# A raw-engine DLRM tower: table gathers, per-sample Gram matrices folded into pair features, and a three-layer MLP pipelined over batch tiles

A Trainium2 kernel in raw Bass, reviewed for correctness before it was run.

## The reference

~~~python
import numpy as np
import jax
import jax.numpy as jnp
def _softmax(x, axis=-1):
    return jax.nn.softmax(x, axis=axis)
def _gelu(x):
    return jax.nn.gelu(x, approximate=True)
def _silu(x):
    return jax.nn.silu(x)
def _sigmoid(x):
    return jax.nn.sigmoid(x)
def _layernorm(x, axis=-1, eps=1e-05):
    m = jnp.mean(x, axis=axis, keepdims=True)
    v = jnp.var(x, axis=axis, keepdims=True)
    return (x - m) / jnp.sqrt(v + eps)
def _scatter_add(tgt, idx, src, axis=0):
    return tgt.at[idx].add(src)
def _segment_sum(src, seg, n):
    return jax.ops.segment_sum(src, seg, n)
kernel_name = 'mk_dlrm_tower_d1_rec_r8_55f27a'
def setup_inputs(seed: int=0):
    np.random.seed(seed)
    _w = jnp.asarray
    def _rec_inputs():
        import jax
        import jax.numpy as jnp
        _tk = jax.random.key(seed)
        ids = jnp.stack([jax.random.randint(jax.random.fold_in(_tk, 200 + f), (2048,), 0, v, jnp.int32) for f, v in enumerate([1000, 1000, 12500, 1000, 1250, 125000, 1250, 12500, 1000, 1250, 12500, 1000, 12500, 1000, 1250, 1000, 1250, 12500, 1000, 12500, 1000, 1250, 12500, 1250, 1000, 1000])], axis=1)
        tbl_0 = 0.05 * jax.random.normal(jax.random.fold_in(_tk, 500 + 0), (1000, 128), jnp.float32)
        tbl_1 = 0.05 * jax.random.normal(jax.random.fold_in(_tk, 500 + 1), (1000, 128), jnp.float32)
        tbl_2 = 0.05 * jax.random.normal(jax.random.fold_in(_tk, 500 + 2), (12500, 128), jnp.float32)
        tbl_3 = 0.05 * jax.random.normal(jax.random.fold_in(_tk, 500 + 3), (1000, 128), jnp.float32)
        tbl_4 = 0.05 * jax.random.normal(jax.random.fold_in(_tk, 500 + 4), (1250, 128), jnp.float32)
        tbl_5 = 0.05 * jax.random.normal(jax.random.fold_in(_tk, 500 + 5), (125000, 128), jnp.float32)
        tbl_6 = 0.05 * jax.random.normal(jax.random.fold_in(_tk, 500 + 6), (1250, 128), jnp.float32)
        tbl_7 = 0.05 * jax.random.normal(jax.random.fold_in(_tk, 500 + 7), (12500, 128), jnp.float32)
        tbl_8 = 0.05 * jax.random.normal(jax.random.fold_in(_tk, 500 + 8), (1000, 128), jnp.float32)
        tbl_9 = 0.05 * jax.random.normal(jax.random.fold_in(_tk, 500 + 9), (1250, 128), jnp.float32)
        tbl_10 = 0.05 * jax.random.normal(jax.random.fold_in(_tk, 500 + 10), (12500, 128), jnp.float32)
        tbl_11 = 0.05 * jax.random.normal(jax.random.fold_in(_tk, 500 + 11), (1000, 128), jnp.float32)
        tbl_12 = 0.05 * jax.random.normal(jax.random.fold_in(_tk, 500 + 12), (12500, 128), jnp.float32)
        tbl_13 = 0.05 * jax.random.normal(jax.random.fold_in(_tk, 500 + 13), (1000, 128), jnp.float32)
        tbl_14 = 0.05 * jax.random.normal(jax.random.fold_in(_tk, 500 + 14), (1250, 128), jnp.float32)
        tbl_15 = 0.05 * jax.random.normal(jax.random.fold_in(_tk, 500 + 15), (1000, 128), jnp.float32)
        tbl_16 = 0.05 * jax.random.normal(jax.random.fold_in(_tk, 500 + 16), (1250, 128), jnp.float32)
        tbl_17 = 0.05 * jax.random.normal(jax.random.fold_in(_tk, 500 + 17), (12500, 128), jnp.float32)
        tbl_18 = 0.05 * jax.random.normal(jax.random.fold_in(_tk, 500 + 18), (1000, 128), jnp.float32)
        tbl_19 = 0.05 * jax.random.normal(jax.random.fold_in(_tk, 500 + 19), (12500, 128), jnp.float32)
        tbl_20 = 0.05 * jax.random.normal(jax.random.fold_in(_tk, 500 + 20), (1000, 128), jnp.float32)
        tbl_21 = 0.05 * jax.random.normal(jax.random.fold_in(_tk, 500 + 21), (1250, 128), jnp.float32)
        tbl_22 = 0.05 * jax.random.normal(jax.random.fold_in(_tk, 500 + 22), (12500, 128), jnp.float32)
        tbl_23 = 0.05 * jax.random.normal(jax.random.fold_in(_tk, 500 + 23), (1250, 128), jnp.float32)
        tbl_24 = 0.05 * jax.random.normal(jax.random.fold_in(_tk, 500 + 24), (1000, 128), jnp.float32)
        tbl_25 = 0.05 * jax.random.normal(jax.random.fold_in(_tk, 500 + 25), (1000, 128), jnp.float32)
        _rk = jax.random.fold_in(_tk, 7)
        r_dense_proj = -0.000520686 + 1.00062 * jax.random.normal(jax.random.fold_in(_rk, 101), (2048, 128), jnp.float32)
        W_top1 = 0.0405887 * jax.random.normal(jax.random.fold_in(_tk, 801), (607, 512), jnp.float32)
        W_top2 = 0.0441942 * jax.random.normal(jax.random.fold_in(_tk, 802), (512, 256), jnp.float32)
        W_top3 = 0.0625 * jax.random.normal(jax.random.fold_in(_tk, 803), (256, 1), jnp.float32)
        b_top1 = jnp.zeros((512,), jnp.float32)
        b_top2 = jnp.zeros((256,), jnp.float32)
        return (r_dense_proj, ids, tbl_0, tbl_1, tbl_2, tbl_3, tbl_4, tbl_5, tbl_6, tbl_7, tbl_8, tbl_9, tbl_10, tbl_11, tbl_12, tbl_13, tbl_14, tbl_15, tbl_16, tbl_17, tbl_18, tbl_19, tbl_20, tbl_21, tbl_22, tbl_23, tbl_24, tbl_25, W_top1, b_top1, W_top2, b_top2, W_top3)
    r_dense_proj, ids, tbl_0, tbl_1, tbl_2, tbl_3, tbl_4, tbl_5, tbl_6, tbl_7, tbl_8, tbl_9, tbl_10, tbl_11, tbl_12, tbl_13, tbl_14, tbl_15, tbl_16, tbl_17, tbl_18, tbl_19, tbl_20, tbl_21, tbl_22, tbl_23, tbl_24, tbl_25, W_top1, b_top1, W_top2, b_top2, W_top3 = _rec_inputs()
    def _L0_rec_setup():
        import jax, jax.numpy as jnp
        import numpy as np
        key = jax.random.key(seed)
        k1, k2 = jax.random.split(key)
        B, N_SPARSE, D = (2048, 26, 128)
        dense_proj = jax.random.normal(k1, (B, D), dtype=jnp.float32)
        sparse_embs = jax.random.normal(k2, (B, N_SPARSE, D), dtype=jnp.float32)
        return {'dense_proj': dense_proj, 'sparse_embs': sparse_embs}
    _L0_rec_all = _L0_rec_setup()
    _L0_rec_in = {k: v for k, v in _L0_rec_all.items() if k in ()}
    del _L0_rec_all
    return {'r_dense_proj': r_dense_proj, 'ids': ids, 'tbl_0': tbl_0, 'tbl_1': tbl_1, 'tbl_2': tbl_2, 'tbl_3': tbl_3, 'tbl_4': tbl_4, 'tbl_5': tbl_5, 'tbl_6': tbl_6, 'tbl_7': tbl_7, 'tbl_8': tbl_8, 'tbl_9': tbl_9, 'tbl_10': tbl_10, 'tbl_11': tbl_11, 'tbl_12': tbl_12, 'tbl_13': tbl_13, 'tbl_14': tbl_14, 'tbl_15': tbl_15, 'tbl_16': tbl_16, 'tbl_17': tbl_17, 'tbl_18': tbl_18, 'tbl_19': tbl_19, 'tbl_20': tbl_20, 'tbl_21': tbl_21, 'tbl_22': tbl_22, 'tbl_23': tbl_23, 'tbl_24': tbl_24, 'tbl_25': tbl_25, 'W_top1': W_top1, 'b_top1': b_top1, 'W_top2': W_top2, 'b_top2': b_top2, 'W_top3': W_top3}
def reference(r_dense_proj, ids, tbl_0, tbl_1, tbl_2, tbl_3, tbl_4, tbl_5, tbl_6, tbl_7, tbl_8, tbl_9, tbl_10, tbl_11, tbl_12, tbl_13, tbl_14, tbl_15, tbl_16, tbl_17, tbl_18, tbl_19, tbl_20, tbl_21, tbl_22, tbl_23, tbl_24, tbl_25, W_top1, b_top1, W_top2, b_top2, W_top3):
    import jax
    import jax.numpy as jnp
    def _L0_rec_ref(dense_proj, sparse_embs):
        import jax, jax.numpy as jnp
        import numpy as np
        all_vecs = jnp.concatenate([dense_proj[:, None, :], sparse_embs], axis=1)
        n = all_vecs.shape[1]
        interactions = jnp.einsum('bnd,bmd->bnm', all_vecs, all_vecs)
        rows, cols = np.triu_indices(n, k=1)
        interact_flat = interactions[:, rows, cols]
        return jnp.concatenate([dense_proj, interact_flat], axis=1)
    e = jnp.stack([tbl_0[ids[:, 0]], tbl_1[ids[:, 1]], tbl_2[ids[:, 2]], tbl_3[ids[:, 3]], tbl_4[ids[:, 4]], tbl_5[ids[:, 5]], tbl_6[ids[:, 6]], tbl_7[ids[:, 7]], tbl_8[ids[:, 8]], tbl_9[ids[:, 9]], tbl_10[ids[:, 10]], tbl_11[ids[:, 11]], tbl_12[ids[:, 12]], tbl_13[ids[:, 13]], tbl_14[ids[:, 14]], tbl_15[ids[:, 15]], tbl_16[ids[:, 16]], tbl_17[ids[:, 17]], tbl_18[ids[:, 18]], tbl_19[ids[:, 19]], tbl_20[ids[:, 20]], tbl_21[ids[:, 21]], tbl_22[ids[:, 22]], tbl_23[ids[:, 23]], tbl_24[ids[:, 24]], tbl_25[ids[:, 25]]], axis=1)
    z = _L0_rec_ref(r_dense_proj, e)
    z = z.reshape(z.shape[0], -1)
    h = jnp.concatenate([z, r_dense_proj], axis=1)
    h = jnp.maximum(h @ W_top1 + b_top1, 0.0)
    h = jnp.maximum(h @ W_top2 + b_top2, 0.0)
    y = h @ W_top3
    return y
_drawn_inputs = setup_inputs
def setup_inputs(seed=0):
    import zlib
    import numpy as np
    out = dict(_drawn_inputs(seed))
    spreads = {'b_top1': (0.0, 0.1), 'b_top2': (0.0, 0.1)}
    factors = {}
    for name, (base, spread) in spreads.items():
        noise = np.random.default_rng([zlib.crc32(name.encode()), seed]).standard_normal(out[name].shape)
        drawn = base * np.exp(spread * noise) if base else spread * noise
        out[name] = jnp.asarray(drawn.astype(out[name].dtype))
    for name, factor in factors.items():
        out[name] = (out[name] * factor).astype(out[name].dtype)
    return out
~~~

## The kernel

A first version; none has passed the check yet.

The kernel computes the whole tower for 2048 samples in 16 tiles of 128, with hand-placed semaphores on all five engines. GpSimd gathers the 26 embedding rows. TensorE turns each vector so that D lies on partitions and forms a 27x26 Gram block per sample. VectorE turns the blocks back with 32x32 transposes and folds the upper triangle into 351 dense columns with one copy and one predicated copy. Rows of `W_top1` are permuted on the host to that order, both copies of the dense features share one summed weight, and `b_top1` rides on a row of ones. The MLP of tile t-1 is interleaved with the transposes of tile t.

~~~python
from contextlib import ExitStack
import numpy as np
import concourse.bass as bass
from concourse import mybir
F32 = mybir.dt.float32
I32 = mybir.dt.int32
ACT = mybir.ActivationFunctionType
ALU = mybir.AluOpType
P = 128
D = 128
TABLES = 26
VECS = TABLES + 1
ROW = 28
HALF = ROW // 2
FOLD = HALF - 1
QUAD = 32
PAIRS = VECS * (VECS - 1) // 2
CHUNKS = 3
CHUNK = PAIRS // CHUNKS
GROUP = 4
GROUPS = -(-VECS // GROUP)
DVE_GROUPS = (0, 2, 4, 6)
ACT_GROUPS = (1, 3, 5)
H1, H2 = 512, 256
def pair_rows():
    rows = []
    for i in range(FOLD):
        for p in range(VECS):
            a, b = (p, i + HALF) if p < i + HALF else (i, p - FOLD)
            rows.append(a * VECS - a * (a + 1) // 2 + b - a - 1)
    return np.array(rows)
def build(nc, dense, ids, tables, w1_dense, w1_pairs, b1, w2, b2, w3, fold_mask, identity, out):
    batch = dense.shape[0]
    tiles = batch // P
    assert tiles % 2 == 0 and tiles >= 4
    with ExitStack() as ctx:
        def sb(name, shape, dt=F32):
            return ctx.enter_context(nc.sbuf_tensor(name, shape, dt))
        def psum(name, shape):
            return ctx.enter_context(nc.psum_tensor(name, shape, F32))
        def sem(name):
            return ctx.enter_context(nc.semaphore(name))
        ids_sb = [sb(f"ids{j}", [P, TABLES], I32) for j in range(2)]
        vecs = [sb(f"vecs{j}", [P, VECS, D]) for j in range(2)]
        vecs_T = sb("vecs_T", [D, P, ROW])
        dense_T = [sb(f"dense_T{j}", [D, P]) for j in range(2)]
        gram_rows = sb("gram_rows", [P, 2, FOLD, QUAD])
        pair_rows_sb = sb("pair_rows_sb", [P, PAIRS])
        pairs_T = sb("pairs_T", [P, CHUNKS, P])
        h1_T = sb("h1_T", [P, H1 // P, P])
        h2_T = sb("h2_T", [P, H2 // P, P])
        y_row = sb("y_row", [1, batch])
        w1d = sb("w1d", [D, 2, H1])
        w1p = sb("w1p", [P, CHUNKS, H1])
        w2_sb = sb("w2_sb", [P, H1 // P, H2])
        b2_sb = sb("b2_sb", [P, H2 // P])
        w3_sb = sb("w3_sb", [P, H2 // P])
        ident = sb("ident", [P, P])
        mask = sb("mask", [P, FOLD, FOLD], I32)
        vec_dve = [psum(f"vec_dve{j}", [P, GROUP, P]) for j in range(2)]
        vec_act = [psum(f"vec_act{j}", [P, GROUP, P]) for j in range(2)]
        gram = psum("gram", [P, QUAD, QUAD])
        small = psum("small", [P, 512])
        hid1 = psum("hid1", [P, H1 // P, P])
        pairs_ps = small[:, 0:CHUNKS * P].rearrange("p (c b) -> p c b", c=CHUNKS)
        hid2 = small[:, 0:H2].rearrange("p (c b) -> p c b", c=H2 // P)
        y_ps = small[0:1, CHUNKS * P:CHUNKS * P + P]
        ids_in = [sem(f"ids_in{j}") for j in range(2)]
        dense_in = [sem(f"dense_in{j}") for j in range(2)]
        gathered = [sem(f"gathered{j}") for j in range(2)]
        gather_begun, fold_begun = sem("gather_begun"), sem("fold_begun")
        ident_in, weights_in, mask_in = sem("ident_in"), sem("weights_in"), sem("mask_in")
        dve_set, w1d_summed = sem("dve_set"), sem("w1d_summed")
        turned_dve, turned_act = sem("turned_dve"), sem("turned_act")
        copied_dve, copied_act = sem("copied_dve"), sem("copied_act")
        gram_ready, gram_turned = sem("gram_ready"), sem("gram_turned")
        half_copied, folded = sem("half_copied"), sem("folded")
        pairs_ready, pairs_copied = sem("pairs_ready"), sem("pairs_copied")
        h1_ready, h1_copied = sem("h1_ready"), sem("h1_copied")
        h2_ready, h2_copied = sem("h2_ready"), sem("h2_copied")
        y_ready, y_copied, y_out = sem("y_ready"), sem("y_copied"), sem("y_out")
        def at(n):
            return bass.ds(n * P, P)
        with nc.Block() as block:
            @block.sync
            def _(sp):
                def load(t, j, first):
                    if not first:
                        sp.wait_ge(turned_dve, 4 * (t - 1))
                    sp.dma_start(ids_sb[j][:, :], ids[at(t), :]).then_inc(ids_in[j], 16)
                    sp.dma_start(vecs[j][:, 0, :], dense[at(t), :]).then_inc(dense_in[j], 16)
                load(0, 0, True)
                load(1, 1, True)
                sp.dma_start(ident[:, :], identity).then_inc(ident_in, 16)
                sp.dma_start(mask[:, :, :].rearrange("p i q -> p (i q)"), fold_mask).then_inc(mask_in, 16)
                sp.dma_start(w1d[:, :, :], w1_dense.rearrange("(c k) n -> k c n", k=D)).then_inc(weights_in, 16)
                sp.dma_start(w1p[0:CHUNK, :, :], w1_pairs.rearrange("(c k) n -> k c n", k=CHUNK)).then_inc(weights_in, 16)
                sp.dma_start(w1p[CHUNK:CHUNK + 1, 0, :], b1).then_inc(weights_in, 16)
                sp.dma_start(w2_sb[:, :, :], w2.rearrange("(c k) n -> k c n", k=P)).then_inc(weights_in, 16)
                sp.dma_start(b2_sb[:, :], b2).then_inc(weights_in, 16)
                sp.dma_start(w3_sb[:, :], w3).then_inc(weights_in, 16)
                with sp.Fori(1, tiles // 2) as r:
                    load(2 * r, 0, False)
                    load(2 * r + 1, 1, False)
                sp.wait_ge(y_copied, tiles)
                sp.dma_start(out, y_row[0:1, :]).then_inc(y_out, 16)
                sp.wait_ge(y_out, 16)
            @block.gpsimd
            def _(pool):
                def gather(t, j, n, first):
                    if not first:
                        pool.wait_ge(turned_dve, 4 * (t - 1))
                    pool.wait_ge(ids_in[j], 16 * n)
                    pool.sem_inc(gather_begun, 1)
                    for k in range(TABLES):
                        nc.gpsimd.indirect_dma_start(
                            out=vecs[j][:, 1 + k, :], out_offset=None, in_=tables[k],
                            in_offset=bass.IndirectOffsetOnAxis(ap=ids_sb[j][:, k:k + 1], axis=0),
                        ).then_inc(gathered[j], 16)
                gather(0, 0, 1, True)
                gather(1, 1, 1, True)
                with pool.Fori(1, tiles // 2) as r:
                    gather(2 * r, 0, r + 1, False)
                    gather(2 * r + 1, 1, r + 1, False)
            @block.tensor
            def _(pe):
                def turn_group(t, j, q):
                    if q in DVE_GROUPS:
                        k = DVE_GROUPS.index(q)
                        n = 4 * t + k
                        bank, ready, copied = vec_dve[k % 2], turned_dve, copied_dve
                    else:
                        k = ACT_GROUPS.index(q)
                        n = 3 * t + k
                        bank, ready, copied = vec_act[(3 * j + k) % 2], turned_act, copied_act
                    if not (isinstance(n, int) and n < 2):
                        pe.wait_ge(copied, n - 1)
                    members = range(q * GROUP, min(VECS, (q + 1) * GROUP))
                    for v in members:
                        last = nc.tensor.transpose(bank[:, v - q * GROUP, :], vecs[j][:, v, :], ident[:, :])
                    last.then_inc(ready, 1)
                    return last
                def pairs_out(t):
                    pe.wait_ge(folded, t + 1)
                    if not (isinstance(t, int) and t < 1):
                        pe.wait_ge(y_copied, t)
                    for c in range(CHUNKS):
                        last = nc.tensor.transpose(
                            pairs_ps[0:CHUNK, c, :],
                            pair_rows_sb[:, c * CHUNK:(c + 1) * CHUNK], ident[:, :])
                    last.then_inc(pairs_ready, 1)
                def layer1(t, j):
                    pe.wait_ge(pairs_copied, t + 1)
                    if not (isinstance(t, int) and t < 1):
                        pe.wait_ge(h1_copied, t)
                    for o in range(H1 // P):
                        cols = slice(o * P, (o + 1) * P)
                        nc.tensor.matmul(hid1[:, o, :], w1d[:, 0, cols], dense_T[j][:, :], start=True, stop=False)
                        for c in range(CHUNKS):
                            k = CHUNK + 1 if c == 0 else CHUNK
                            last = nc.tensor.matmul(hid1[:, o, :], w1p[0:k, c, cols], pairs_T[0:k, c, :],
                                                    start=False, stop=c == CHUNKS - 1)
                    last.then_inc(h1_ready, 1)
                def layer2(t):
                    pe.wait_ge(h1_copied, t + 1)
                    for o in range(H2 // P):
                        for c in range(H1 // P):
                            last = nc.tensor.matmul(hid2[:, o, :], w2_sb[:, c, o * P:(o + 1) * P], h1_T[:, c, :],
                                                    start=c == 0, stop=c == H1 // P - 1)
                    last.then_inc(h2_ready, 1)
                def layer3(t):
                    pe.wait_ge(h2_copied, t + 1)
                    for c in range(H2 // P):
                        last = nc.tensor.matmul(y_ps, w3_sb[:, c:c + 1], h2_T[:, c, :],
                                                start=c == 0, stop=c == H2 // P - 1)
                    last.then_inc(y_ready, 1)
                def gram_part(lo, hi):
                    for g in range(lo, hi):
                        for s in range(P // QUAD):
                            b = s * QUAD + g
                            v = vecs_T[:, b, :]
                            last = nc.tensor.matmul(
                                gram[s * QUAD:s * QUAD + VECS, g, 0:2 * FOLD], v[:, 0:VECS],
                                v.rearrange("d (h n) -> d h n", h=2)[:, :, 0:FOLD], start=True, stop=True)
                    return last
                def tile(t, j, n, first=False, begin=None):
                    pe.wait_ge(dense_in[j], 16 * n)
                    pe.wait_ge(gathered[j], 16 * TABLES * n)
                    turn_group(t, j, 0)
                    turn_group(t, j, 1)
                    turn_group(t, j, 2)
                    if not first:
                        pairs_out(t - 1)
                    turn_group(t, j, 3)
                    if not first:
                        layer1(t - 1, 1 - j)
                    turn_group(t, j, 4)
                    turn_group(t, j, 5)
                    turn_group(t, j, 6)
                    if not first:
                        layer2(t - 1)
                    pe.wait_ge(copied_dve, 4 * t + 4)
                    pe.wait_ge(copied_act, 3 * t + 3)
                    if not first:
                        pe.wait_ge(gram_turned, t)
                    gram_part(0, 8)
                    if not first:
                        layer3(t - 1)
                    gram_part(8, QUAD).then_inc(gram_ready, 1)
                pe.wait_ge(ident_in, 16)
                pe.wait_ge(dve_set, 3)
                tile(0, 0, 1, first=True)
                pe.wait_ge(weights_in, 6 * 16)
                pe.wait_ge(w1d_summed, 1)
                tile(1, 1, 1)
                with pe.Fori(1, tiles // 2) as r:
                    tile(2 * r, 0, r + 1)
                    tile(2 * r + 1, 1, r + 1)
                end = tiles - 1
                pairs_out(end)
                layer1(end, end % 2)
                layer2(end)
                layer3(end)
            def copy_group(engine_copy, bank, q):
                lo, hi = q * GROUP, min(VECS, (q + 1) * GROUP)
                return engine_copy(vecs_T[:, :, lo:hi].rearrange("d b v -> d v b"), bank[:, 0:hi - lo, :])
            @block.vector
            def _(dve):
                def turn(t, first=False):
                    dve.wait_ge(gram_ready, t + 1)
                    nc.vector.transpose(gram_rows[:, :, :, :].rearrange("p h n m -> p (h n m)"),
                                        gram[:, :, 0:2 * FOLD].rearrange("p g n -> p n g")).then_inc(gram_turned, 1)
                    block_ip = pair_rows_sb[:, :].rearrange("p (i m) -> p i m", i=FOLD)
                    dve.wait_ge(gram_turned, t + 1)
                    if not first:
                        dve.wait_ge(pairs_ready, t)
                    nc.vector.tensor_copy(block_ip, gram_rows[:, 1, :, 0:VECS]).then_inc(half_copied, 1)
                    dve.wait_ge(half_copied, t + 1)
                    dve.sem_inc(fold_begun, 1)
                    nc.vector.copy_predicated(block_ip[:, :, HALF:VECS], mask[:, :, :],
                                              gram_rows[:, 0, :, 1:HALF]).then_inc(folded, 1)
                def copies(t, j):
                    for k, q in enumerate(DVE_GROUPS):
                        dve.wait_ge(turned_dve, 4 * t + k + 1)
                        if q == 0:
                            nc.vector.tensor_copy(dense_T[j][:, :], vec_dve[0][:, 0, :])
                        copy_group(nc.vector.tensor_copy, vec_dve[k % 2], q).then_inc(copied_dve, 1)
                nc.vector.memset(gram[:, 0:16, :], 0.0).then_inc(dve_set, 1)
                nc.vector.memset(gram[:, 16:32, :], 0.0).then_inc(dve_set, 1)
                nc.vector.memset(pairs_T[96:P, :, :], 1.0).then_inc(dve_set, 1)
                copies(0, 0)
                dve.wait_ge(mask_in, 16)
                dve.wait_ge(weights_in, 6 * 16)
                nc.vector.tensor_tensor(w1d[:, 0, :], w1d[:, 0, :], w1d[:, 1, :], ALU.add).then_inc(w1d_summed, 1)
                turn(0, first=True)
                copies(1, 1)
                with dve.Fori(1, tiles // 2) as r:
                    turn(2 * r - 1)
                    copies(2 * r, 0)
                    turn(2 * r)
                    copies(2 * r + 1, 1)
                turn(tiles - 1)
            @block.scalar
            def _(act):
                def copy(t, j, k):
                    act.wait_ge(turned_act, 3 * t + k + 1)
                    copy_group(nc.scalar.copy, vec_act[(3 * j + k) % 2], ACT_GROUPS[k]).then_inc(copied_act, 1)
                def pairs(t):
                    act.wait_ge(pairs_ready, t + 1)
                    nc.scalar.copy(pairs_T[0:CHUNK, :, :], pairs_ps[0:CHUNK, :, :]).then_inc(pairs_copied, 1)
                def relu1(t):
                    act.wait_ge(h1_ready, t + 1)
                    nc.scalar.activation(h1_T[:, :, :], hid1[:, :, :], ACT.Relu).then_inc(h1_copied, 1)
                def relu2(t):
                    act.wait_ge(h2_ready, t + 1)
                    nc.scalar.activation(h2_T[:, 0, :], hid2[:, 0, :], ACT.Relu, bias=b2_sb[:, 0:1])
                    nc.scalar.activation(h2_T[:, 1, :], hid2[:, 1, :], ACT.Relu,
                                         bias=b2_sb[:, 1:2]).then_inc(h2_copied, 1)
                def result(t):
                    act.wait_ge(y_ready, t + 1)
                    nc.scalar.copy(y_row[0:1, at(t)], y_ps).then_inc(y_copied, 1)
                def tile(t, j):
                    copy(t, j, 0)
                    pairs(t - 1)
                    copy(t, j, 1)
                    relu1(t - 1)
                    copy(t, j, 2)
                    relu2(t - 1)
                    result(t - 1)
                for k in range(3):
                    copy(0, 0, k)
                act.wait_ge(dve_set, 3)
                act.wait_ge(weights_in, 6 * 16)
                tile(1, 1)
                with act.Fori(1, tiles // 2) as r:
                    tile(2 * r, 0)
                    tile(2 * r + 1, 1)
                end = tiles - 1
                pairs(end)
                relu1(end)
                relu2(end)
                result(end)
def kernel(**inputs):
    import concourse.bacc as bacc
    from concourse.bass_utils import run_bass_kernel_spmd
    nc = bacc.Bacc("TRN2", target_bir_lowering=False, num_devices=1)
    w1 = np.asarray(inputs["W_top1"])
    dense = np.ascontiguousarray(inputs["r_dense_proj"])
    arrays = {
        "dense": dense,
        "ids": np.ascontiguousarray(inputs["ids"]),
        "w1_dense": np.ascontiguousarray(np.concatenate([w1[0:D], w1[D + PAIRS:]], axis=0)),
        "w1_pairs": np.ascontiguousarray(w1[D:D + PAIRS][pair_rows()]),
        "b1": np.ascontiguousarray(np.asarray(inputs["b_top1"]).reshape(1, H1)),
        "w2": np.ascontiguousarray(inputs["W_top2"]),
        "b2": np.ascontiguousarray(np.asarray(inputs["b_top2"]).reshape(H2 // P, P).T),
        "w3": np.ascontiguousarray(np.asarray(inputs["W_top3"]).reshape(H2 // P, P).T),
        "fold_mask": np.ascontiguousarray(np.broadcast_to(
            np.triu(np.ones((FOLD, FOLD), np.int32)).reshape(1, -1), (P, FOLD * FOLD))),
        "identity": np.eye(P, dtype=np.float32),
    }
    for k in range(TABLES):
        arrays[f"tbl_{k}"] = np.ascontiguousarray(inputs[f"tbl_{k}"])
    ap = {name: nc.dram_tensor(name, a.shape, mybir.dt.from_np(a.dtype), kind="ExternalInput").ap()
          for name, a in arrays.items()}
    out = nc.dram_tensor("y", (1, dense.shape[0]), F32, kind="ExternalOutput").ap()
    build(nc, ap["dense"], ap["ids"], [ap[f"tbl_{k}"] for k in range(TABLES)], ap["w1_dense"], ap["w1_pairs"],
          ap["b1"], ap["w2"], ap["b2"], ap["w3"], ap["fold_mask"], ap["identity"], out)
    r = run_bass_kernel_spmd(nc, [arrays], core_ids=[0])
    return r.results[0]["y"].reshape(dense.shape[0], 1)
~~~

## The check

The check is the build for the chip, then a run in the instruction-level simulator with its race detector on. The run must end, and the outputs must be finite and agree with the reference within bounds. The ways it can end:

A. it passes
B. a data race: two accesses to the same memory (SBUF, PSUM or DRAM) that nothing orders, a PSUM bank conflict among them
C. a semaphore race: a wait that different increments can meet, or an increment or clear that is not ordered with a wait and can change what the wait sees
D. deadlock or hang: instructions wait on each other for ever, whether the build finds the cycle, the simulator stops, or the run times out
E. NaN or inf turns up in an output or on the way
F. wrong values: finite, but they differ from the reference by more than the check allows
G. a read of memory that was never written or still holds another tile's data, or an access out of bounds
H. the build refuses the kernel: no space, an operand or instruction that the hardware rules do not allow, or a check of the builder such as low-precision accumulation
I. the chip stops the program with an error

## The review, before the run

**PSUM space.** `vec_dve` and `vec_act` take four banks, `gram` two, `small` and `hid1` one each. That is exactly eight, each starting on a bank boundary. SBUF use is about 76 KiB per partition.

**Transpose banks.** The DVE group number is n = 4t+k, so bank n%2 = k%2. The ACT number is 3t+k, and `(3 * j + k) % 2` has the same parity. `pe.wait_ge(copied, n - 1)` requires copies 0..n-2, so the previous user of the bank is out.

**The shared bank `small`.** `pairs_ps`, `hid2` and `y_ps` overlap or share the bank.
- `pairs_out(t)` waits `y_copied >= t`.
- `layer2` follows `pairs_copied` and `h1_copied`.
- `layer3` waits `h2_copied`.

TensorE therefore never writes while ScalarE reads. Accumulation groups in `hid1`, `hid2` and `y_ps` run one after another, so a later `start=True` clears no open group.

**`gram`.** TensorE waits `gram_turned >= t` before writing, and VectorE waits `gram_ready >= t+1` before reading. Matmuls write only 27 of each 32 partitions. The two memsets cover the other five, which the 32x32 transpose reads, and TensorE waits `dve_set >= 3`.

**Single-buffered `vecs_T`.** VectorE refills it after `turn(t)`, which waited `gram_ready`. ScalarE waits `turned_act >= 3(t+1)+1`, raised by transposes behind the Gram matmuls in TensorE order. Column 27 is never written; `lhsT` uses 0:27 and `rhs` uses 0..12 and 14..26, so it is never read.

**`vecs` and `ids_sb` reuse.** `4 * (t - 1)` is reached when group 6, the last group, of tile t-2 ends. TensorE had already waited for all 26 gathers of that tile (`16 * TABLES * n`), so the index reads are over too. Each slot has its own semaphores, and n = r+1 matches the loads per slot. `weights_in` has six DMAs against `6 * 16`.

**VectorE against itself.** Transpose to copy waits `gram_turned`. Copy to predicated copy waits `half_copied`. The next overwrite of `gram_rows` is ordered by `folded` to TensorE to `gram_ready`. `pair_rows_sb` is guarded by `pairs_ready >= t`.

**MLP buffers.** `dense_T[j]` is rewritten after group 0 of tile t+2, behind `layer1(t)`. `pairs_T`, `h1_T` and `h2_T` are each rewritten only after a later TensorE result that follows their readers. `w1d` is summed before `w1d_summed`.

**Deadlock, tile 1.** ScalarE runs copy 0, pairs, copy 1, relu1, copy 2, relu2, result. TensorE offers group 1, pairs, group 3, layer 1, group 5, layer 2, layer 3 in the same order. VectorE finishes `turn(0)` before `copies(1, 1)`, and of `turn(0)` TensorE needs only `folded >= 1` before group 4 needs `copied_dve >= 5`. No cycle exists. Loops cover tiles 2..15 and the epilogue covers MLP tile 15.

**Fold.** Slot (i, p) holds (p, i+14) when p < i+14. Otherwise the mask q >= i with q = p-14 selects `gram_rows[:, 0, i, 1 + q]`, the pair (i, p-13). That gives 13*27 = 351 distinct pairs and agrees with `pair_rows()`. The row index formula is that of `triu_indices`.

**Bias row.** `pairs_T[96:P]` is set to ones, ScalarE overwrites rows up to 116, and row 117 stays one. It meets `b1` only in chunk 0, with k = 118.

**Numerics.** Everything is fp32, so rounding is the only difference.

**Least trust.** The operand forms in the Gram stage deserve the least trust. The matmul output is `[27, 26]` while `rhs` is `[128, 2, 13]`. The vector transpose has a flat 832-element output and a strided `[128, 26, 32]` PSUM input across two banks. Element counts match and 832 = 26*32, but a strict shape check would refuse them. Output partition 96 is a legal column tile by the Trainium skill's "TensorE: Matmul & The Clock Gate". VectorE and ScalarE also write interleaved strided columns of `vecs_T` concurrently; the bytes are disjoint, so only a coarse detector would object.

Chances: A 67%, B 8%, C 3%, D 3%, E 1%, F 5%, G 3%, H 9%, I 1%.

Forecast: A.

## The result

The version passed the check.

## Why

The pass shows that the build accepted the operands, that the run ended without a reported race, and that the values agreed with the reference. No earlier try and no run with a part left out is shown. What follows is read from the code, and every slip named is not run.

**The shared bank `small`.** `pairs_ps` and `hid2` overlap, and `y_ps` sits in the same bank behind them. `layer2` follows `layer1` on TensorE, and `layer1` waited for `pairs_copied`, so the pair columns are out before `hid2` overwrites them. `layer3` waits `pe.wait_ge(h2_copied, t + 1)`. The next use, `pairs_out(t)`, waits `pe.wait_ge(y_copied, t)`. Nothing else covers that last step: TensorE's waits on `copied_act` are met by ScalarE copies that stand before `result(t-1)` in ScalarE's order. Without the line, TensorE could write the bank while ScalarE reads `y_ps`, and the two meet in the quadrant of partitions 0 to 31.

**The transpose banks.** Group n follows group n-2 in the same bank. `pe.wait_ge(copied, n - 1)` needs n-1 copies, that is copies 0 to n-2. A wait for n-2 would let some transposes, those of groups 4 and 6 for example, overwrite a bank that is still being read; others are covered by the waits before the Gram matmuls of the previous tile. The ScalarE bank index `(3 * j + k) % 2` has the parity of 3t+k, since j is t modulo 2.

**The single `vecs_T`.** VectorE runs `turn(t)` before `copies(t+1, ...)`, and `turn(t)` waits `gram_ready`, which the last Gram matmul of tile t raises. ScalarE waits `turned_act`, raised by transposes that TensorE issues after those matmuls. VectorE's waits on `turned_dve` give the same order. With `copies(t+1, ...)` ahead of `turn(t)`, VectorE would wait for groups 4 and 6 of tile t+1, which TensorE issues after `pairs_out(t)`, and that waits for `folded` from `turn(t)`: a deadlock.

**The fold.** With g as the sample within a quadrant, the 32x32 transpose gives `gram_rows[b, h, i, a]` as the product of vectors a and 14h+i, for b = 32s+g. The copy puts pair (p, i+14) in slot (i, p). The mask `np.triu` is set where q >= i, that is p >= i+14, and puts (i, p-13) there. `pair_rows()` uses the same split, `p < i + HALF`. A mask strictly above the diagonal would leave slot p = i+14 holding the product of a vector with itself: finite and wrong.

**`pair_rows_sb`.** `turn(t)` waits `dve.wait_ge(pairs_ready, t)`, so the transposes of tile t-1 have read it. The wait on `gram_ready` in the same `turn(t)` covers this too, since TensorE issues `pairs_out(t-1)` before the Gram matmuls of tile t.

**The rows nobody computes.** The Gram matmuls write 27 of each 32 partitions, while the vector transpose reads all 32. The two memsets of `gram`, with `pe.wait_ge(dve_set, 3)`, keep that read from meeting unwritten memory. Columns 27 to 31 of `gram_rows` are then never used: the copy takes `0:VECS` and the predicated copy takes `1:HALF`.

**Gathers.** Each slot has its own `gathered[j]`, and TensorE waits for the full total, `16 * TABLES * n`. The slot is refilled only after `4 * (t - 1)` increments of `turned_dve`, which group 6 of tile t-2 completes. A single semaphore for both slots could fill the count from the other tile's rows.

**Not settled.** `gather_begun` and `fold_begun` are incremented, and no line waits on them. The pass does not show whether those increments are needed. It also gives no margin on the numeric bounds.

## On a chip

The simulator pass does not show that fp32 matmul rounding on a chip stays within the check's bounds; nothing shown settles that. The zeros in the five spare partitions of each `gram` quadrant should survive the matmuls, since the Trainium skill's page "PSUM — Partial Sum Buffer" reports that data on the inactive partitions of a written quadrant is left untouched. The fp32 vector transpose that reads two PSUM banks in one instruction was not run on a chip.

## The review in hindsight

The forecast was right. The deciding step was closing each reuse with a count or an engine order, above all for `small`, `vecs_T` and `pair_rows_sb`, and checking the fold slot by slot against `pair_rows()`.

The stated doubt was the Gram operand forms: `[27, 26]` against `[128, 2, 13]`, and the flat 832-element transpose output. The review noted that the element counts match and gave refusal by the build 9%. The build accepted both forms, which no line of the kernel alone could prove.

There are two small flaws. The review never mentions `gather_begun` and `fold_begun`, two semaphores that are incremented and never waited on; a semaphore count should list them even if only to call them harmless. The SBUF figure of "about 76 KiB" is loose: the listed tensors add up to 76,288 bytes per partition, which is about 74.5 KiB. Neither affects the outcome.

## What to carry to other kernels

When several results share one PSUM bank, go round the whole cycle of users and find the wait for each handover, the one from the last reader back to the first writer included. The Trainium skill's page "PSUM — Partial Sum Buffer" says that two engines on the same bank and quadrant collide even at disjoint columns, so separate columns are no protection. When an instruction reads a full 32-partition block that matmuls fill only in part, check that something wrote the rest first. When the host permutes weights to match an on-chip layout, derive the layout slot by slot and compare it with the permutation.
